# Two-layer graph network aggregating messages by gathers and one-hot matmuls

A Trainium2 kernel in raw Bass, and a series of changes to it. Each change is traced through the code, then its result is given.

Layer 0 gathers node rows, adds edge features, applies Relu, and sums messages per destination by one-hot matmuls into `agg`, which the vector engine adds into windows of `acc`. Layer 1 runs the steps of `each` on five engines: one stream gathers `table` rows and sums them into `agg`, while another builds one-hot chunks `hi_hot` and `key_hot`, multiplies them into `built`, copies these to `counts`, and applies them to `x_parts`. The applied sums pass through `prod`, `slot_ps` and `put` before the vector engine adds them into `acc`. Many buffers have two slots, and counting semaphores such as `l_chunk`, `l_built`, `l_counts`, `l_added` and `l_moved` order writers and readers across engines. If a range test fails, `general_sums` recomputes the sums without assuming those ranges.

## The inputs

The reference program's inputs, by name, type and shape:

~~~text
x: float32 [12500, 32]
src: int32 [400000]
dst: int32 [400000]
edge_attr_32: float32 [400000, 32]
L0_gnn_eps: float32 [1]
~~~

## The kernel

This version passes the check below. Parts that the changes do not touch are left out, as marked.

~~~python
import concourse.bass as bass
from concourse import mybir
from contextlib import ExitStack
F32, BF16, F16, I32, U32 = mybir.dt.float32, mybir.dt.bfloat16, mybir.dt.float16, mybir.dt.int32, mybir.dt.uint32
ALU = mybir.AluOpType
ACT = mybir.ActivationFunctionType
AX = mybir.AxisListType
P = 128
PARTS = 3
SPAN = 8
LN_EPS = 1e-5
ROUND = 12582912.0
def build(nc, x, src, dst, edge, eps, out, table, x1):
    N, D = x.shape
    E = src.shape[0]
    J = 25
    GE = P * J
    G = E // GE
    W = P
    C = -(-N // P)
    DE = D + 1
    D3 = PARTS * D
    TAIL = N - (P - 1) * C
    JG = 17
    NC = (E // P - JG) // (J + JG)
    NG = NC + 1
    CE0 = NG * JG * P
    KEYS = C * SPAN
    HK = KEYS // 2
    CH = 5
    HT = [13, J - 13]
    HS = [n * SPAN for n in HT]
    assert G * GE == E and G % 2 == 1 and NC % 2 == 0 and NC <= P and CE0 + NC * GE == E and CE0 % GE == 0
    assert 0 < TAIL <= C and HK <= 512 and max(HS) <= P and J % CH == 0 and J - 1 <= C
    with ExitStack() as ctx:
        def allocators(stack):
            return (lambda name, shape, dt=F32: stack.enter_context(nc.sbuf_tensor(name, shape, dt)),
                    lambda name: stack.enter_context(nc.psum_tensor(name, [P, 512], F32)))
        sb, pb = allocators(ctx)
        def sem(name):
            return ctx.enter_context(nc.semaphore(name))
        iota_i = sb("iota_i", [P, P], I32)
        iota = sb("iota", [P, P])
        iota_b = sb("iota_b", [P, P], BF16)
        col_i = sb("col_i", [P, 1], I32)
        col = sb("col", [P, 1])
        low_i = sb("low_i", [P, 2], I32)
        low = sb("low", [P, 2])
        ident = sb("ident", [P, P])
        fold = sb("fold", [D3, D])
        ones = sb("ones", [P, 1])
        zero_bf = sb("zero_bf", [P, P], BF16)
        eps_t = sb("eps_t", [P, 1])
        ln_eps = sb("ln_eps", [P, 1])
        acc = sb("acc", [D3, P * C + W])
        r_out = sb("r_out", [P, C])
        r_in = sb("r_in", [P, C])
        x_parts = sb("x_parts", [P, C, D3], BF16)
        hi_all = sb("hi_all", [P, J, NC])
        key_all = sb("key_all", [P, J, NC])
# ... lines 61 to 79 left out
            def __init__(self, s):
                self.s, self.n = s, 0
            def __call__(self, ins):
                ins.then_inc(self.s, 1)
                self.n += 1
                return self.n
        V, A, PE = Tally(s_v), Tally(s_a), Tally(s_pe)
        def last_dim(ap, n):
            return ap.unsqueeze(2).to_broadcast([ap.shape[0], ap.shape[1], n])
        def tiles_of(ap, n):
            return ap.unsqueeze(1).to_broadcast([P, n, P])
        def load_indices(sp, g, n, src_d, dst_d, base_d, s):
            e0, ne = g * (n * P), n * P
            sp.dma_start(src_d, src[bass.ds(e0, ne)].rearrange("(p j) -> p j", p=P)).then_inc(s, 16)
            sp.dma_start(dst_d, dst[bass.ds(e0, ne)].rearrange("(p j) -> p j", p=P)).then_inc(s, 16)
            if base_d is not None:
                sp.dma_start(base_d, dst[bass.ds(e0, 1)].unsqueeze(0).to_broadcast([P, 1])).then_inc(s, 16)
        def load_edges(sp, g, edge_d, s):
            e0 = g * GE
            sp.dma_start(edge_d.rearrange("p j d -> p (j d)"),
                         edge[bass.ds(e0, GE), :].rearrange("(p j) d -> p (j d)", p=P)).then_inc(s, 16)
        def gathers(gp, n, nodes, rows_d, src_d, s):
            for j in range(n):
                gp.indirect_dma_start(
                    rows_d[:, j, :], None, nodes,
                    bass.IndirectOffsetOnAxis(ap=src_d[:, j:j + 1].bitcast(U32), axis=0),
                ).then_inc(s, 16)
        first_layer = ctx.enter_context(ExitStack())
        x_0 = first_layer.enter_context(nc.sbuf_tensor("x_0", [P, C, D], F32))
        with nc.Block() as block:
            @block.gpsimd
            def _(gp):
                gp.iota(iota_i[:, :], [[1, P]], base=0, channel_multiplier=0).then_inc(s_const, 1)
                gp.iota(col_i[:, :], [[0, 1]], base=0, channel_multiplier=1).then_inc(s_const, 1)
            @block.vector
            def _(ve):
                V(ve.memset(zero_bf[:, :], 0.0))
                V(ve.memset(ones[:, :], 1.0))
                V(ve.memset(ln_eps[:, :], LN_EPS))
                ve.wait_ge(s_const, 2)
                V(ve.tensor_copy(iota[:, :], iota_i[:, :]))
                V(ve.tensor_copy(iota_b[:, :], iota_i[:, :]))
                V(ve.tensor_copy(col[:, :], col_i[:, :]))
                V(ve.tensor_scalar(low_i[:, 0:1], col_i[:, :], D - 1, None, ALU.bitwise_and))
                n = V(ve.tensor_scalar(low_i[:, 1:2], col_i[:, :], SPAN - 1, None, ALU.bitwise_and))
                ve.wait_ge(s_v, n)
                V(ve.tensor_scalar(ident[:, :], iota[:, :], col[:, 0:1], None, ALU.is_equal))
                n = V(ve.tensor_copy(low[:, :], low_i[:, :]))
                ve.wait_ge(s_v, n)
                V(ve.tensor_scalar(fold[:, :], iota[0:D3, 0:D], low[0:D3, 0:1], None, ALU.is_equal))
        n_const = V.n
        def layer_0():
            turns = G // 2
            def both(engine, step):
                with engine.Fori(0, turns) as i:
                    for slot in range(2):
                        step(i, slot, i * 2 + slot)
                step(turns, 0, G - 1)
            with ExitStack() as own:
                sb, pb = allocators(own)
                src_t = sb("src_t", [P, 2, J], I32)
                dst_t = sb("dst_t", [P, 2, J], I32)
                base_t = sb("base_t", [P, 2, 1], I32)
# ... lines 143 to 166 left out
                VG = 10
                TB = 512 // NC
                ROUNDS = [(what, t, min(TB, J - t)) for what in range(2) for t in range(0, J, TB)]
                def prepare_dve(ve):
                    def after(ins):
                        ve.wait_ge(s_v, V(ins))
                    V(ve.memset(x_0[:, :, :], 0.0))
                    V(ve.memset(msg[:, :, D:DE], 1.0))
# ... lines 175 to 198 left out
                def prepare_pe(te):
                    te.wait_ge(s_v, n_keys)
                    for k, (what, t, m) in enumerate(ROUNDS):
                        if k >= 2:
# ... lines 203 to 206 left out
                        PE(last)
                    te.wait_ge(s_v, n_bad)
                    for h in range(2):
                        te.matmul(misc[0:HS[h], h * NC:(h + 1) * NC], pick[:, h, 0:HS[h]], first[:, :], start=True, stop=True)
                    PE(te.matmul(misc[0:1, 2 * NC:2 * NC + 1], bad[:, :], ones[0:NC, :], start=True, stop=True))
                with nc.Block() as block:
                    @block.vector
                    def _(ve):
                        nonlocal n_keys, n_bad, v0
                        n_keys, _, n_bad = prepare_dve(ve)
                        v0 = V.n
                        def step(i, slot, g):
                            v = g * VG + v0
                            ve.wait_ge(s_in[slot], (i + 1) * 64)
                            ve.tensor_scalar(rel[:, :], dst_t[:, slot, :], base_t[:, slot, 0:1], None, ALU.subtract).then_inc(s_v, 1)
                            base = ve.value_load(dst_t[0:1, slot, 0:1], min_val=0, max_val=N - 1)
                            ve.tensor_scalar(quot[:, :], src_t[:, slot, :], 0.5 - C / 2, 1.0 / C, ALU.add, ALU.mult).then_inc(s_v, 1)
                            ve.wait_ge(s_v, v + 2)
                            ve.tensor_scalar(s_hi[:, :], quot[:, :], ROUND, ROUND, ALU.add, ALU.subtract).then_inc(s_v, 1)
                            ve.wait_ge(s_v, v + 3)
                            ve.scalar_tensor_tensor(s_lo[:, :], s_hi[:, :], -float(C), src_t[:, slot, :], ALU.mult, ALU.add).then_inc(s_v, 1)
                            ve.tensor_tensor(hi_hot[:, :, :], tiles_of(iota[:, :], J), last_dim(s_hi[:, :], P), ALU.is_equal).then_inc(s_v, 1)
                            ve.wait_ge(s_v, v + 4)
                            ve.tensor_tensor(lo_hot[:, :, :], tiles_of(iota[:, :], J)[:, :, 0:C], last_dim(s_lo[:, :], C), ALU.is_equal).then_inc(s_v, 1)
                            ve.tensor_tensor(dst_hot[:, :, :], tiles_of(iota[:, :], J), last_dim(rel[:, :], W), ALU.is_equal).then_inc(s_v, 1)
                            ve.wait_ge(s_rows[slot], (i + 1) * (16 * J))
                            ve.tensor_tensor(edge_t[:, slot, :, :], edge_t[:, slot, :, :], rows[:, slot, :, :], ALU.add).then_inc(s_v, 1)
                            ve.wait_ge(s_agg, g + 1)
                            window = acc[0:DE, bass.ds(base, W)]
                            ve.tensor_tensor(window, window, agg[:, :], ALU.add).then_inc(s_v, 1)
                            ve.tensor_reduce(counted[D:DE, bass.ds(g, 1)], agg[D:DE, :], AX.X, ALU.add).then_inc(s_v, 1)
                        both(ve, step)
                    @block.sync
                    def _(sp):
                        def load(g, slot):
                            load_indices(sp, g, J, src_t[:, slot, :], dst_t[:, slot, :], base_t[:, slot, :], s_in[slot])
                            load_edges(sp, g, edge_t[:, slot, :, :], s_in[slot])
                        for slot in range(2):
                            load(slot, slot)
                        sp.dma_start(c_dst[:, :, :].rearrange("g j p -> g (j p)"), dst[CE0:E].rearrange("(g e) -> g e", e=GE)).then_inc(s_prep, 16)
                        sp.dma_start(c_src[:, :, :].rearrange("g j p -> g (j p)"), src[CE0:E].rearrange("(g e) -> g e", e=GE)).then_inc(s_prep, 16)
                        with nc.allow_non_contiguous_dma(reason="one index of each tile, once"):
                            sp.dma_start(first_i[:, :], dst[CE0:E].rearrange("(g j p) -> j g p", p=P, j=J)[:, :, 0]).then_inc(s_prep, 16)
                            sp.dma_start(first_g[:, :], dst[0:CE0].rearrange("(a g e) -> a g e", a=1, e=JG * P)[:, :, 0]).then_inc(s_prep, 16)
                        sp.dma_start(eps_t[:, :], eps.unsqueeze(0).to_broadcast([P, 1])).then_inc(s_x, 16)
                        sp.wait_ge(s_v, n_const + 1)
                        sp.dma_start(x_0[0:P - 1, :, :], x[0:(P - 1) * C, :].rearrange("(p c) d -> p c d", c=C)).then_inc(s_x, 16)
                        sp.dma_start(x_0[P - 1:P, 0:TAIL, :], x[(P - 1) * C:N, :].unsqueeze(0)).then_inc(s_x, 16)
                        def refill(i, slot, g):
                            sp.wait_ge(s_a, g + (len(ROUNDS) + 1))
                            load(g + 2, slot)
                        with sp.Fori(0, turns - 1) as i:
                            for slot in range(2):
                                refill(i, slot, i * 2 + slot)
                        refill(turns - 1, 0, G - 3)
                    @block.gpsimd
                    def _(gp):
                        for h in range(2):
                            gp.iota(pick_i[:, h, :], [[1, max(HT)], [0, SPAN]], base=h * HT[0], channel_multiplier=0).then_inc(s_const, 1)
                        def step(i, slot, g):
                            gp.wait_ge(s_in[slot], (i + 1) * 64)
                            gp.sem_inc(s_mark, 1)
                            gathers(gp, J, x[:, :], rows[:, slot, :, :], src_t[:, slot, :], s_rows[slot])
                        both(gp, step)
                    @block.scalar
                    def _(sc):
                        for k, (what, t, m) in enumerate(ROUNDS):
                            sc.wait_ge(s_pe, k + 1)
                            A(sc.activation((hi_all, key_all)[what][:, t:t + m, :],
                                            turn[k % 2][:, 0:m * NC].rearrange("p (t g) -> p t g", g=NC), ACT.Copy))
                        def step(i, slot, g):
                            sc.wait_ge(s_v, g * VG + (v0 + 8))
                            sc.activation(msg[:, :, 0:D], edge_t[:, slot, :, :], ACT.Relu).then_inc(s_a, 1)
                        both(sc, step)
                    @block.tensor
                    def _(te):
                        te.wait_ge(s_v, n_const)
                        te.matmul(hist[:, :], zero_bf[:, :], zero_bf[:, 0:C], start=True, stop=False)
                        prepare_pe(te)
                        def step(i, slot, g):
                            te.wait_ge(s_v, g * VG + (v0 + 6))
                            for j in range(J):
                                te.matmul(hist[:, :], hi_hot[:, j, :], lo_hot[:, j, :], start=False, stop=False)
                            te.wait_ge(s_a, g + (len(ROUNDS) + 1))
                            for j in range(J):
                                last = te.matmul(agg[:, :], msg[:, j, :], dst_hot[:, j, :], start=(j == 0), stop=(j == J - 1))
                            last.then_inc(s_agg, 1)
                        both(te, step)
                        PE(te.matmul(hist[:, :], zero_bf[:, :], zero_bf[:, 0:C], start=False, stop=True))
                V.n += VG * G
                A.n += G
                with nc.Block() as block:
                    @block.vector
                    def _(ve):
                        ve.wait_ge(s_v, V.n)
                        n = V(ve.tensor_reduce(count[D:DE, :], counted[D:DE, :], AX.X, ALU.add))
                        ve.wait_ge(s_v, n)
                        V(ve.tensor_scalar(lost[D:DE, :], count[D:DE, :], float(E), None, ALU.not_equal))
                general_sums(0, x[:, :], J, DE, (src_t, dst_t, rows, rel, dst_hot, agg), edge_t, msg)
        n_keys = n_bad = v0 = 0
        def layer_1():
            LAST = NC + 1
            def each(engine, step, last):
                step(0, 0, 0)
                step(1, 1, 0)
                with engine.Fori(0, NC // 2 - 1) as i:
                    for slot in range(2):
                        step(i * 2 + (2 + slot), slot, i + 1)
                for k in range(NC, last + 1):
                    step(k, k % 2, k // 2)
            def within(k, lo, hi):
                return not isinstance(k, int) or lo <= k <= hi
            with ExitStack() as own:
                sb, pb = allocators(own)
                src_t = sb("src_1", [P, 2, JG], I32)
                dst_t = sb("dst_1", [P, 2, JG], I32)
                base_t = sb("base_1", [P, 2, 1], I32)
                rows = sb("rows_1", [P, 2, JG, D3], BF16)
                rel = sb("rel_1", [P, JG])
                dst_hot = sb("dst_hot_1", [P, JG, W], BF16)
                reach = sb("reach", [P, 2, NG])
                ends = sb("ends", [P, 2])
                outside = sb("outside", [P, 1])
                hi_g = sb("hi_g", [P, 2, J])
                key_g = sb("key_g", [P, 2, J])
                hi_hot = sb("hi_hot_1", [P, 2, CH, P], BF16)
                key_hot = sb("key_hot", [P, 2, CH, KEYS], BF16)
                counts = sb("counts", [P, 2, C, J * SPAN], BF16)
                prod = sb("prod", [D3, J * SPAN])
                slots = sb("slots", [max(HS), 2, D])
                place_hot = sb("place_hot", [max(HS), 2, W])
                built = [own.enter_context(nc.psum_tensor(f"built{k}", [P, 2, 512], F32)) for k in range(2)]
                applied = pb("applied")[0:D3, 0:J * SPAN]
                agg = pb("agg_1")[0:D3, 0:W]
                small = pb("small")
                slot_ps = small[0:max(HS), 0:2 * D]
                put = small[0:D, 2 * D:2 * D + W]
                key_iota = sb("key_iota", [P, KEYS], F16)[:, :]
                l_in = [sem(f"l_in{k}") for k in range(2)]
                l_rows = [sem(f"l_rows{k}") for k in range(2)]
                l_hot = sem("l_hot")
                l_rel = sem("l_rel")
                l_keys = sem("l_keys")
                l_chunk = sem("l_chunk")
                l_place = sem("l_place")
                l_added = sem("l_added")
                l_moved = sem("l_moved")
                l_sum = sem("l_sum")
                l_built = sem("l_built")
                l_applied = sem("l_applied")
                l_slot = sem("l_slot")
                l_put = sem("l_put")
                l_counts = sem("l_counts")
                l_reach = sem("l_reach")
                l_prod = sem("l_prod")
                l_iota = sem("l_iota")
                iota_k = counts[:, 1, 0:SPAN, :].rearrange("p a b -> p (a b)")[:, 0:2 * KEYS].bitcast(I32)
                def counts_of(slot, t):
                    return (counts[:, slot, :, t * SPAN:(t + 1) * SPAN].rearrange("p (h c) d -> p h c d", h=2),
                            built[(slot + t) % 2][:, :, 0:HK].rearrange("p h (c d) -> p h c d", d=SPAN))
                with nc.Block() as block:
                    @block.sync
                    def _(sp):
                        def step(g, slot, use):
                            if within(g, 2, NG):
                                sp.wait_ge(l_rows[slot], use * (16 * JG))
                                sp.wait_ge(l_hot, g - 1)
                            load_indices(sp, g, JG, src_t[:, slot, :], dst_t[:, slot, :], base_t[:, slot, :], l_in[slot])
                        each(sp, step, NG - 1)
                    @block.gpsimd
                    def _(gp):
                        gp.iota(iota_k, [[1, KEYS]], base=0, channel_multiplier=0).then_inc(l_iota, 1)
                        def step(g, slot, use):
                            gp.wait_ge(l_in[slot], (use + 1) * 48)
                            gp.sem_inc(s_mark, 1)
                            if within(g, 2, NG):
                                gp.wait_ge(l_sum, g - 1)
                                gp.sem_inc(s_mark, 1)
                            gathers(gp, JG, table[:, :], rows[:, slot, :, :], src_t[:, slot, :], l_rows[slot])
                        each(gp, step, NG - 1)
                    @block.vector
                    def _(ve):
                        ve.wait_ge(l_iota, 1)
                        ve.tensor_copy(key_iota, iota_k).then_inc(l_iota, 1)
                        ve.wait_ge(l_iota, 2)
                        ve.sem_inc(l_moved, 1)
                        def step(k, slot, use):
# ... lines 394 to 397 left out
                            HJ = JG // 2
                            def dst_hots(j0, j1):
                                return ve.tensor_tensor(dst_hot[:, j0:j1, :], tiles_of(iota_b[:, :], j1 - j0),
                                                        last_dim(rel[:, j0:j1], W), ALU.is_equal)
                            def chunk(q):
                                if not building:
                                    return
                                r = (slot + q) % 2
                                if not (isinstance(k, int) and k * J + q * CH < 2 * CH):
                                    ve.wait_ge(l_built, k * J + (q * CH - CH))
                                ve.tensor_tensor(hi_hot[:, r, :, :], tiles_of(iota_b[:, :], CH), last_dim(hi_g[:, slot, q * CH:(q + 1) * CH], P), ALU.is_equal)
                                for t in range(CH):
                                    last = ve.tensor_scalar(key_hot[:, r, t, :], key_iota, key_g[:, slot, q * CH + t:q * CH + t + 1], None, ALU.is_equal)
                                last.then_inc(l_chunk, 1)
                            if building:
                                ve.tensor_copy(hi_g[:, slot, :], hi_all[:, :, bass.ds(k, 1)].squeeze(2)).then_inc(l_keys, 1)
                                ve.tensor_copy(key_g[:, slot, :], key_all[:, :, bass.ds(k, 1)].squeeze(2)).then_inc(l_keys, 1)
                                ve.wait_ge(l_keys, k * 2 + 2)
                            chunk(0)
                            if hot:
                                if within(k, 1, NG - 1):
                                    ve.wait_ge(l_hot, k)
                                ve.wait_ge(l_in[slot], (use + 1) * 48)
                                ve.tensor_scalar(rel[:, :], dst_t[:, slot, :], base_t[:, slot, 0:1], None, ALU.subtract).then_inc(l_rel, 1)
                            if adding:
                                base = ve.value_load(first_g[0:1, bass.ds(k - 1, 1)], min_val=0, max_val=N - 1)
                                ve.wait_ge(l_sum, k)
                                if within(k, 2, NG):
                                    ve.wait_ge(l_moved, k - 1)
                                window = acc[:, bass.ds(base, W)]
                                ve.tensor_tensor(window, window, agg[:, :], ALU.add).then_inc(l_added, 1)
                            if hot:
                                ve.wait_ge(l_rel, k + 1)
                                ve.tensor_reduce(reach[:, 0:1, bass.ds(k, 1)].squeeze(2), rel[:, :], AX.X, ALU.max).then_inc(l_reach, 1)
                                ve.tensor_reduce(reach[:, 1:2, bass.ds(k, 1)].squeeze(2), rel[:, :], AX.X, ALU.min).then_inc(l_reach, 1)
                            chunk(1)
                            if hot:
                                dst_hots(0, HJ)
                            chunk(2)
                            if placing:
                                for h in range(2):
                                    ve.tensor_scalar(place_hot[0:HS[h], h, :], iota[0:HS[h], :], place[0:HS[h], h, bass.ds(k - 2, 1)], None, ALU.is_equal)
                                ve.wait_ge(l_slot, k - 1)
                                for h in range(2):
                                    last = ve.tensor_copy(slots[0:HS[h], h, :], slot_ps[0:HS[h], h * D:(h + 1) * D])
                                last.then_inc(l_place, 1)
                            chunk(3)
                            if hot:
                                dst_hots(HJ, JG).then_inc(l_hot, 1)
                            chunk(4)
                            if placing:
                                first = ve.value_load(first_i[0:1, bass.ds(k - 2, 1)], min_val=0, max_val=N - 1)
                                ve.wait_ge(l_put, k - 1)
                                ve.wait_ge(l_added, k if within(k, 2, NG) else NG)
                                window = acc[0:D, bass.ds(first, W)]
                                ve.tensor_tensor(window, window, put, ALU.add).then_inc(l_moved, 1)
                        each(ve, step, LAST)
                    @block.scalar
                    def _(sc):
                        def step(k, slot, use):
                            if within(k, 0, NC - 1):
                                for t in range(J):
                                    if t == 0 and within(k, 2, NC - 1):
                                        sc.wait_ge(l_applied, k - 1)
                                    sc.wait_ge(l_built, k * J + (t + 1))
                                    sc.activation(*counts_of(slot, t), ACT.Copy).then_inc(l_counts, 1)
                            if within(k, 1, NC):
                                sc.wait_ge(l_applied, k)
                                if within(k, 2, NC):
                                    sc.wait_ge(l_slot, k - 1)
                                sc.activation(prod[:, :], applied[:, :], ACT.Copy).then_inc(l_prod, 1)
                        each(sc, step, LAST)
                    @block.tensor
                    def _(te):
                        def step(k, slot, use):
                            other = 1 - slot
                            other_use = use + slot
                            gathered = within(k, 1, NG)
                            building = within(k, 0, NC - 1)
                            applying = within(k, 1, NC)
                            placing = within(k, 2, NC + 1)
                            for t in range(J):
                                if building:
                                    r = (slot + t // CH) % 2
                                    if t % CH == 0:
                                        te.wait_ge(l_chunk, k * (J // CH) + (t // CH + 1))
                                    if not (isinstance(k, int) and k * J + t < 2):
                                        te.wait_ge(l_counts, k * J + (t - 1))
                                    for h in range(2):
                                        last = te.matmul(built[(slot + t) % 2][:, h, 0:HK], hi_hot[:, r, t % CH, :],
                                                         key_hot[:, r, t % CH, h * HK:(h + 1) * HK], start=True, stop=True)
                                    last.then_inc(l_built, 1)
                                if gathered and t == 0:
                                    te.wait_ge(l_rows[other], other_use * (16 * JG))
                                    te.wait_ge(l_hot, k)
                                    if within(k, 2, NG):
                                        te.wait_ge(l_added, k - 1)
                                    for j in range(JG):
                                        last = te.matmul(agg[:, :], rows[:, other, j, :], dst_hot[:, j, :], start=(j == 0), stop=(j == JG - 1))
                                    last.then_inc(l_sum, 1)
                                if applying and t > 0:
                                    if t == 1:
                                        te.wait_ge(l_counts, k * J)
                                        if within(k, 2, NC):
                                            te.wait_ge(l_prod, k - 1)
                                    for c in range(C * (t - 1) // (J - 1), C * t // (J - 1)):
                                        last = te.matmul(applied[:, :], x_parts[:, c, :], counts[:, other, c, :], start=(c == 0), stop=(c == C - 1))
                                    if t == J - 1:
                                        last.then_inc(l_applied, 1)
                                if placing and t == 4:
                                    te.wait_ge(l_prod, k - 1)
                                    te.wait_ge(l_moved, k - 1)
                                    for h in range(2):
                                        last = te.matmul(slot_ps[0:HS[h], h * D:(h + 1) * D], prod[:, h * HS[0]:h * HS[0] + HS[h]],
                                                         fold[:, :], start=True, stop=True)
                                    last.then_inc(l_slot, 1)
                                if placing and t == 18:
                                    te.wait_ge(l_place, k - 1)
                                    for h in range(2):
                                        last = te.matmul(put, slots[0:HS[h], h, :], place_hot[0:HS[h], h, :], start=(h == 0), stop=(h == 1))
                                    last.then_inc(l_put, 1)
                        each(te, step, LAST)
                with nc.Block() as block:
                    @block.vector
                    def _(ve):
                        ve.wait_ge(l_reach, 2 * NG)
                        V(ve.tensor_reduce(ends[:, 0:1], reach[:, 0, :], AX.X, ALU.max))
                        ve.wait_ge(s_v, V(ve.tensor_reduce(ends[:, 1:2], reach[:, 1, :], AX.X, ALU.min)))
                        ve.wait_ge(s_v, V(ve.tensor_scalar(outside[:, :], ends[:, 0:1], float(W - 1), None, ALU.is_gt)))
                        V(ve.scalar_tensor_tensor(outside[:, :], ends[:, 1:2], 0.0, outside[:, :], ALU.is_lt, ALU.add))
                        ve.wait_ge(s_pe, PE.n + 1)
                        V(ve.scalar_tensor_tensor(lost1[:, :], small[0:1, 0:1], 0.0, lost1[:, :], ALU.is_gt, ALU.max))
                    @block.tensor
                    def _(te):
                        te.wait_ge(s_v, V.n - 1)
                        PE(te.matmul(small[0:1, 0:1], outside[:, :], ones[:, :], start=True, stop=True))
                general_sums(1, table[:, :], CH, D3, (src_t, dst_t, rows, rel, dst_hot, agg), None, None)
        def general_sums(layer, nodes, n, M, buffers, edge_t, msg):
# ... lines 536 to 540 left out
            B = 2 if layer == 0 else 1
            IN = 48 if layer == 0 else 32
            VT = B + 3 * C
            with nc.Block() as block:
                def when_lost(engine):
                    engine.wait_ge(s_v, v0)
                    said = engine.value_load(lost[D:DE, 0:1], min_val=0, max_val=1)
                    if layer == 1:
                        said = said + engine.value_load(lost1[:, :], min_val=0, max_val=1)
                    return engine.If(said > 0)
                @block.sync
                def _(sp):
                    with when_lost(sp):
                        with sp.Fori(0, groups) as g:
                            sp.wait_ge(g_v, g * VT + 1)
                            load_indices(sp, g, n, src_t[:, 0, 0:n], dst_t[:, 0, 0:n], None, g_in)
                            if layer == 0:
                                load_edges(sp, g, edge_t[:, 0, :, :], g_in)
                @block.gpsimd
                def _(gp):
                    with when_lost(gp):
                        with gp.Fori(0, groups) as g:
                            gp.wait_ge(g_in, (g + 1) * IN)
                            gp.sem_inc(s_mark, 1)
                            gathers(gp, n, nodes, rows[:, 0, :, :], src_t[:, 0, :], g_rows)
                @block.vector
                def _(ve):
                    with when_lost(ve):
                        ve.memset(acc[:, :], 0.0).then_inc(g_v, 1)
                        with ve.Fori(0, groups) as g:
                            v = g * VT + 1
                            ve.wait_ge(g_in, (g + 1) * IN)
                            ve.tensor_copy(rel[:, 0:n], dst_t[:, 0, 0:n]).then_inc(g_v, 1)
                            if layer == 0:
                                ve.wait_ge(g_rows, (g + 1) * (16 * n))
                                ve.tensor_tensor(edge_t[:, 0, :, :], edge_t[:, 0, :, :], rows[:, 0, :, :], ALU.add).then_inc(g_v, 1)
                            with ve.Fori(0, C) as w:
                                u = v + B + w * 3
                                ve.wait_ge(g_v, u)
                                ve.tensor_tensor(dst_hot[:, 0:n, :], tiles_of(iota[:, :], n), last_dim(rel[:, 0:n], W), ALU.is_equal).then_inc(g_v, 1)
                                ve.wait_ge(g_v, u + 1)
                                ve.tensor_scalar(rel[:, 0:n], rel[:, 0:n], float(W), None, ALU.subtract).then_inc(g_v, 1)
                                ve.wait_ge(g_pe, g * C + w + 1)
                                window = acc[0:M, bass.ds(w * W, W)]
                                ve.tensor_tensor(window, window, agg[0:M, :], ALU.add).then_inc(g_v, 1)
                if layer == 0:
                    @block.scalar
                    def _(sc):
                        with when_lost(sc):
                            with sc.Fori(0, groups) as g:
                                sc.wait_ge(g_v, g * VT + 3)
                                sc.activation(msg[:, :, 0:D], edge_t[:, 0, :, :], ACT.Relu).then_inc(g_a, 1)
                @block.tensor
                def _(te):
                    with when_lost(te):
                        with te.Fori(0, groups) as g:
                            if layer == 0:
                                te.wait_ge(g_a, g + 1)
                            else:
                                te.wait_ge(g_rows, (g + 1) * (16 * n))
                            te.sem_inc(s_mark, 1)
                            with te.Fori(0, C) as w:
                                te.wait_ge(g_v, g * VT + w * 3 + (B + 2))
                                for j in range(n):
                                    lhs = msg[:, j, :] if layer == 0 else rows[:, 0, j, :]
                                    last = te.matmul(agg[0:M, :], lhs, dst_hot[:, j, :], start=(j == 0), stop=(j == n - 1))
                                last.then_inc(g_pe, 1)
        def in_steps(steps):
            tallies = {"vector": V, "scalar": A, "tensor": PE}
# ... lines 610 to 614 left out
            with nc.Block() as block:
                for engine, register in (("vector", block.vector), ("scalar", block.scalar),
# ... lines 617 to 620 left out
                    @register
                    def _(eng, mine=mine, engine=engine):
                        for _, name, after, issue in mine:
                            for a in after:
                                eng.wait_ge(*done[a])
                            if engine in tallies:
                                tallies[engine](issue(eng))
                            else:
                                issue(eng)
        def finish(layer, x_n):
            K, TC = (DE, 14) if layer == 0 else (D3, 5)
            rounds = [(c, min(TC, C - c)) for c in range(0, C, TC)]
            CUT = -(-len(rounds) // 2)
            with ExitStack() as own:
# ... lines 635 to 643 left out
                steps = []
                def add(engine, name, after, issue):
                    steps.append((engine, name, after, issue))
                def turned(te, k):
                    c0, n = rounds[k]
                    for t in range(n):
                        c = c0 + t
                        last = te.transpose(turn[k % 4][:, t * K:(t + 1) * K], acc[0:K, c:c + (P - 1) * C + 1:C], ident[0:K, 0:K])
                    return last
# ... lines 653 to 663 left out
                for h, (c0, c1, last_round) in enumerate(parts):
                    def wide(ap, c0=c0, c1=c1):
                        return ap[:, c0:c1].unsqueeze(2).to_broadcast([P, c1 - c0, D])
                    def of(t, c0=c0, c1=c1):
                        return t[:, c0:c1, 0:D]
                    def cols(t, c0=c0, c1=c1):
                        return t[:, c0:c1]
                    q = []
                    def step(engine, name, after, issue, h=h, q=q):
                        q.append((engine, f"{name} {'ab'[h]}", [f"{a} {'ab'[h]}" if isinstance(a, str) else f"{a[0]}" for a in after], issue))
                    last_sums = (f"sums {last_round}",)
# ... lines 675 to 699 left out
                            def cut(c0=c0, c1=c1, n=n):
                                return x_parts[:, c0:c1, n * D:(n + 1) * D]
# ... lines 702 to 718 left out
                    def ready(ve):
                        ve.wait_ge(s_x, 48)
                        return ve.tensor_scalar(eps_t[:, :], eps_t[:, :], 2.0, None, ALU.add)
# ... lines 722 to 725 left out
                    def ready(ve):
                        ve.wait_ge(s_x, 64)
                        return ve.memset(scale[:, :], 1.0)
# ... lines 729 to 739 left out
                def all_stored(sp, n=stored[0]):
                    sp.wait_ge(s_out, n)
# ... lines 742 to 744 left out
        hist = first_layer.enter_context(nc.psum_tensor("hist", [P, 512], F32))[:, 0:C]
# ... lines 746 to 749 left out
        with nc.sbuf_tensor("x_1", [P, C, D], F32) as x_1:
            finish(1, x_1)
_INS = ['x', 'src', 'dst', 'edge_attr_32', 'L0_gnn_eps']
def kernel(**inputs):
# ... lines 754 to 759 left out
    for name in _INS:
        a = _np.ascontiguousarray(inputs[name])
        arrays[f"in_{name}"] = a
        args.append(nc.dram_tensor(f"in_{name}", a.shape, _mybir.dt.from_np(a.dtype), kind="ExternalInput").ap())
    n, d = inputs['x'].shape
    out = nc.dram_tensor("out", (n, d), _mybir.dt.float32, kind="ExternalOutput").ap()
    padded = -(-n // P) * P
    table = nc.dram_tensor("table", (padded, PARTS * d), _mybir.dt.bfloat16, kind="Internal").ap()
    x1 = nc.dram_tensor("x1", (padded, d), _mybir.dt.float32, kind="Internal").ap()
# ... lines 769 to 772 left out
~~~

## The check

Each version is built for the chip and then run in the instruction-level simulator with its race detector on. The run must end, and the outputs must be finite and agree with the reference within bounds. A version can fail by a data race (a PSUM bank conflict among them), a semaphore race, a deadlock, NaN or inf, wrong values, a read of memory that it has not written, or a refusal by the build. The simulator fills memory that was never written with NaN and refuses most reads of bytes that still belong to an earlier tile.

## Change 1, to the kernel above

~~~diff
--- before.py
+++ after.py
@@ -7,7 +7,7 @@
 AX = mybir.AxisListType
 P = 128
 PARTS = 3
-SPAN = 8
+SPAN = 7
 LN_EPS = 1e-5
 ROUND = 12582912.0
 def build(nc, x, src, dst, edge, eps, out, table, x1):
@@ -21,16 +21,16 @@
     DE = D + 1
     D3 = PARTS * D
     TAIL = N - (P - 1) * C
-    JG = 17
-    NC = (E // P - JG) // (J + JG)
-    NG = NC + 1
+    JG = 16
+    NG = 3 * J
+    NC = G - NG * JG // J
     CE0 = NG * JG * P
     KEYS = C * SPAN
     HK = KEYS // 2
     CH = 5
     HT = [13, J - 13]
     HS = [n * SPAN for n in HT]
-    assert G * GE == E and G % 2 == 1 and NC % 2 == 0 and NC <= P and CE0 + NC * GE == E and CE0 % GE == 0
+    assert G * GE == E and G % 2 == 1 and NC <= P and C % 2 == 0 and CE0 + NC * GE == E and CE0 % GE == 0
     assert 0 < TAIL <= C and HK <= 512 and max(HS) <= P and J % CH == 0 and J - 1 <= C
     with ExitStack() as ctx:
         def allocators(stack):
@@ -44,7 +44,7 @@
         iota_b = sb("iota_b", [P, P], BF16)
         col_i = sb("col_i", [P, 1], I32)
         col = sb("col", [P, 1])
-        low_i = sb("low_i", [P, 2], I32)
+        high = sb("high", [P, 2])
         low = sb("low", [P, 2])
         ident = sb("ident", [P, P])
         fold = sb("fold", [D3, D])
@@ -120,11 +120,14 @@
                 V(ve.tensor_copy(iota[:, :], iota_i[:, :]))
                 V(ve.tensor_copy(iota_b[:, :], iota_i[:, :]))
                 V(ve.tensor_copy(col[:, :], col_i[:, :]))
-                V(ve.tensor_scalar(low_i[:, 0:1], col_i[:, :], D - 1, None, ALU.bitwise_and))
-                n = V(ve.tensor_scalar(low_i[:, 1:2], col_i[:, :], SPAN - 1, None, ALU.bitwise_and))
+                for q, m in enumerate((D, SPAN)):
+                    n = V(ve.tensor_scalar(high[:, q:q + 1], col_i[:, :], 0.5 - m / 2, 1.0 / m, ALU.add, ALU.mult))
                 ve.wait_ge(s_v, n)
+                n = V(ve.tensor_scalar(high[:, :], high[:, :], ROUND, ROUND, ALU.add, ALU.subtract))
                 V(ve.tensor_scalar(ident[:, :], iota[:, :], col[:, 0:1], None, ALU.is_equal))
-                n = V(ve.tensor_copy(low[:, :], low_i[:, :]))
+                ve.wait_ge(s_v, n)
+                for q, m in enumerate((D, SPAN)):
+                    n = V(ve.scalar_tensor_tensor(low[:, q:q + 1], high[:, q:q + 1], -float(m), col[:, :], ALU.mult, ALU.add))
                 ve.wait_ge(s_v, n)
                 V(ve.tensor_scalar(fold[:, :], iota[0:D3, 0:D], low[0:D3, 0:1], None, ALU.is_equal))
         n_const = V.n
@@ -305,14 +308,15 @@
                 general_sums(0, x[:, :], J, DE, (src_t, dst_t, rows, rel, dst_hot, agg), edge_t, msg)
         n_keys = n_bad = v0 = 0
         def layer_1():
-            LAST = NC + 1
+            LAST = max(NC + 1, NG)
+            pairs = min(NC, NG) // 2 - 1
             def each(engine, step, last):
                 step(0, 0, 0)
                 step(1, 1, 0)
-                with engine.Fori(0, NC // 2 - 1) as i:
+                with engine.Fori(0, pairs) as i:
                     for slot in range(2):
                         step(i * 2 + (2 + slot), slot, i + 1)
-                for k in range(NC, last + 1):
+                for k in range(2 + 2 * pairs, last + 1):
                     step(k, k % 2, k // 2)
             def within(k, lo, hi):
                 return not isinstance(k, int) or lo <= k <= hi
@@ -335,10 +339,11 @@
                 prod = sb("prod", [D3, J * SPAN])
                 slots = sb("slots", [max(HS), 2, D])
                 place_hot = sb("place_hot", [max(HS), 2, W])
-                built = [own.enter_context(nc.psum_tensor(f"built{k}", [P, 2, 512], F32)) for k in range(2)]
+                built = [own.enter_context(nc.psum_tensor(f"built{k}", [P, 2, 512], F32)) for k in range(3)]
                 applied = pb("applied")[0:D3, 0:J * SPAN]
-                agg = pb("agg_1")[0:D3, 0:W]
-                small = pb("small")
+                shared = pb("shared")
+                agg = shared[0:D3, 0:W]
+                small = shared[:, W:512]
                 slot_ps = small[0:max(HS), 0:2 * D]
                 put = small[0:D, 2 * D:2 * D + W]
                 key_iota = sb("key_iota", [P, KEYS], F16)[:, :]
@@ -360,10 +365,13 @@
                 l_reach = sem("l_reach")
                 l_prod = sem("l_prod")
                 l_iota = sem("l_iota")
-                iota_k = counts[:, 1, 0:SPAN, :].rearrange("p a b -> p (a b)")[:, 0:2 * KEYS].bitcast(I32)
+                iota_k = dst_hot[:, :, :].rearrange("p j w -> p (j w)")[:, 0:2 * KEYS].bitcast(I32)
+                RING = [t % 3 for t in range(J - 1)] + [1]
+                def since(t):
+                    return next(d for d in range(1, J) if RING[(t - d) % J] == RING[t])
                 def counts_of(slot, t):
                     return (counts[:, slot, :, t * SPAN:(t + 1) * SPAN].rearrange("p (h c) d -> p h c d", h=2),
-                            built[(slot + t) % 2][:, :, 0:HK].rearrange("p h (c d) -> p h c d", d=SPAN))
+                            built[RING[t]][:, :, 0:HK].rearrange("p h (c d) -> p h c d", d=SPAN))
                 with nc.Block() as block:
                     @block.sync
                     def _(sp):
@@ -481,10 +489,10 @@
                                     r = (slot + t // CH) % 2
                                     if t % CH == 0:
                                         te.wait_ge(l_chunk, k * (J // CH) + (t // CH + 1))
-                                    if not (isinstance(k, int) and k * J + t < 2):
-                                        te.wait_ge(l_counts, k * J + (t - 1))
+                                    if not (isinstance(k, int) and k * J + t < since(t)):
+                                        te.wait_ge(l_counts, k * J + (t + 1 - since(t)))
                                     for h in range(2):
-                                        last = te.matmul(built[(slot + t) % 2][:, h, 0:HK], hi_hot[:, r, t % CH, :],
+                                        last = te.matmul(built[RING[t]][:, h, 0:HK], hi_hot[:, r, t % CH, :],
                                                          key_hot[:, r, t % CH, h * HK:(h + 1) * HK], start=True, stop=True)
                                     last.then_inc(l_built, 1)
                                 if gathered and t == 0:
~~~

The change sets SPAN to 7 and JG to 16, resizes NG and NC, computes low by rounded division, moves iota_k into dst_hot, cycles three built buffers through RING, and puts agg and small in one bank, shared. Two things are to be checked: whether te's matmuls into shared never overlap vector accesses to agg, slot_ps or put, and whether since(t) makes te wait for the last read of built[RING[t]].

`pb("shared")` is one 2 KiB bank; `agg` is its columns 0 to 127 and `slot_ps` starts at column 128, both from partition 0. The Trainium skill (PSUM — Partial Sum Buffer) demands a semaphore between a TensorE write and a VectorE read of one bank and quadrant, whatever the columns. In step k te fills `agg` at t == 0 and raises `l_sum` to k; the vector engine then reads `agg` and raises `l_added` to k.

At `if placing and t == 4:` te waits for `l_prod` and `l_moved` at k - 1. `l_prod` is the scalar engine's; `l_moved` belongs to vector step k - 1, or at k = 2 to `ve.sem_inc(l_moved, 1)`. At t == 0 te waited for `l_hot` k and `l_added` k - 1, both from step k - 1, and for chunk(0), issued before the addition. Nothing covers step k's read of `agg`.

`since(t)` is 4, 2, 4 for t = 0, 1, 2, then 3, and 2 at t = 24, so `l_counts` names the previous copy of that buffer. Rotation holds; the `slot_ps` write can collide with the `agg` read.

Verdict: it fails with a data race.

Result: the version failed with a data race.

~~~text
PsumBankConflict: PSUM bank conflict (core 0): PE WRITE(shared) and the earlier DVE READ(shared) both use PSUM bank 7, partitions 0-31, and nothing orders them: the earlier instruction is DVE instruction #1402 and engine PE is only synchronized with DVE instructions through #1400. Two engines may not access one 2048-byte PSUM bank within the same 32-partition quadrant at the same time, reads included and whether or not their bytes overlap (here partitions 0-95 on DVE and 0-90 on PE): the bank is one single-ported RAM per partition and the hardware does not arbitrate. On trn2 the NEFF runs to completion and NRT reports TRAINIUM_NC_ERROR_TYPE_PSUM_COLLISION (NRT_EXEC_COMPLETED_WITH_ERR, code 1004), a colliding read can return corrupted data and a colliding Activation or DVE write is mostly dropped; measured for every pairing of a PE write, an Activation read or write and a DVE read or write in one block, clean across quadrants and across banks. Order the two with a semaphore wait, or put them on different banks. (neuron-cc's scheduler fences such pairs, in a pass concourse does not run; Tile serializes the accesses to each PSUM bank.)
[cut]
~~~

## Change 2, to the kernel above

~~~diff
--- before.py
+++ after.py
@@ -44,7 +44,7 @@
         iota_b = sb("iota_b", [P, P], BF16)
         col_i = sb("col_i", [P, 1], I32)
         col = sb("col", [P, 1])
-        low_i = sb("low_i", [P, 2], I32)
+        high = sb("high", [P, 2])
         low = sb("low", [P, 2])
         ident = sb("ident", [P, P])
         fold = sb("fold", [D3, D])
@@ -120,11 +120,14 @@
                 V(ve.tensor_copy(iota[:, :], iota_i[:, :]))
                 V(ve.tensor_copy(iota_b[:, :], iota_i[:, :]))
                 V(ve.tensor_copy(col[:, :], col_i[:, :]))
-                V(ve.tensor_scalar(low_i[:, 0:1], col_i[:, :], D - 1, None, ALU.bitwise_and))
-                n = V(ve.tensor_scalar(low_i[:, 1:2], col_i[:, :], SPAN - 1, None, ALU.bitwise_and))
+                for q, m in enumerate((D, SPAN)):
+                    n = V(ve.tensor_scalar(high[:, q:q + 1], col_i[:, :], 0.5 - m / 2, 1.0 / m, ALU.add, ALU.mult))
                 ve.wait_ge(s_v, n)
+                n = V(ve.tensor_scalar(high[:, :], high[:, :], ROUND, ROUND, ALU.add, ALU.subtract))
                 V(ve.tensor_scalar(ident[:, :], iota[:, :], col[:, 0:1], None, ALU.is_equal))
-                n = V(ve.tensor_copy(low[:, :], low_i[:, :]))
+                ve.wait_ge(s_v, n)
+                for q, m in enumerate((D, SPAN)):
+                    n = V(ve.scalar_tensor_tensor(low[:, q:q + 1], high[:, q:q + 1], -float(m), col[:, :], ALU.mult, ALU.add))
                 ve.wait_ge(s_v, n)
                 V(ve.tensor_scalar(fold[:, :], iota[0:D3, 0:D], low[0:D3, 0:1], None, ALU.is_equal))
         n_const = V.n
@@ -305,7 +308,8 @@
                 general_sums(0, x[:, :], J, DE, (src_t, dst_t, rows, rel, dst_hot, agg), edge_t, msg)
         n_keys = n_bad = v0 = 0
         def layer_1():
-            LAST = NC + 1
+            LAST = max(NC + 1, NG)
+            pairs = min(NC, NG) // 2 - 1
             def each(engine, step, last):
                 step(0, 0, 0)
                 step(1, 1, 0)
@@ -419,6 +423,7 @@
                                     ve.wait_ge(l_hot, k)
                                 ve.wait_ge(l_in[slot], (use + 1) * 48)
                                 ve.tensor_scalar(rel[:, :], dst_t[:, slot, :], base_t[:, slot, 0:1], None, ALU.subtract).then_inc(l_rel, 1)
+                            chunk(1)
                             if adding:
                                 base = ve.value_load(first_g[0:1, bass.ds(k - 1, 1)], min_val=0, max_val=N - 1)
                                 ve.wait_ge(l_sum, k)
@@ -492,6 +497,7 @@
                                     te.wait_ge(l_hot, k)
                                     if within(k, 2, NG):
                                         te.wait_ge(l_added, k - 1)
+                                        te.wait_ge(l_moved, k - 1)
                                     for j in range(JG):
                                         last = te.matmul(agg[:, :], rows[:, other, j, :], dst_hot[:, j, :], start=(j == 0), stop=(j == JG - 1))
                                     last.then_inc(l_sum, 1)
@@ -504,8 +510,9 @@
                                         last = te.matmul(applied[:, :], x_parts[:, c, :], counts[:, other, c, :], start=(c == 0), stop=(c == C - 1))
                                     if t == J - 1:
                                         last.then_inc(l_applied, 1)
-                                if placing and t == 4:
+                                if placing and t == 7:
                                     te.wait_ge(l_prod, k - 1)
+                                    te.wait_ge(l_added, k if gathered else NG)
                                     te.wait_ge(l_moved, k - 1)
                                     for h in range(2):
                                         last = te.matmul(slot_ps[0:HS[h], h * D:(h + 1) * D], prod[:, h * HS[0]:h * HS[0] + HS[h]],
~~~

The change computes low by rounded division, adds a chunk(1) call before the addition into acc, adds te waits on l_moved and l_added, and moves the slot_ps matmuls to t == 7. Two things are to be checked: whether l_chunk counts match finished hi_hot and key_hot chunks that are not rewritten while te reads them, and whether the added te waits form no cycle with the vector engine's waits.

`chunk(1)` now stands before `if adding:` and still stands after the two reach reductions. Each call writes `hi_hot[:, r, :, :]` and five `key_hot` rows, then adds one to `l_chunk`. In step 0 both calls have r = 1, and `k * J + q * CH` is 5, below 10, so neither waits for `l_built`. No vector line between them waits for `l_chunk`, the only semaphore the first call raises; `ve.wait_ge(l_rel, k + 1)` is met by the subtraction issued before that call. The second write of `hi_hot` is therefore unordered after the first.

The repeated values are equal, so that rewrite alone would not change the result. The count would: `l_chunk` gains 6 per step against `J // CH` = 5, so te's wait for 3 at t == 10 can be met before chunk(2) writes. The rewrite precedes chunk(2) and is met first.

The added waits close no circle: `l_moved` k - 1 needs `l_put` k - 2, raised at t == 18 of te's step k - 1, and `l_added` k needs `l_sum` k, raised at t == 0. The unordered rewrite of `hi_hot` remains.

Verdict: it fails with a data race.

Result: the version failed with a data race.

~~~text
RaceCondition: Single-core race (core 0)
WRITE(hi_hot_1) without proper synchronization with prior op WRITE(hi_hot_1) which is DVE instruction #1327, but this WRITE is only synchronized with DVE instructions through #1326.
Prior Instruction I-1822 : DVE TensorTensor out=[dt.bfloat16@hi_hot_1_set+640:[[1280, 128], [1, 640]]] in=[dt.bfloat16@iota_b_set:[[128, 128], [0, 5], [1, 128]], dt.float32@hi_g_set+5:[[50, 128], [1, 5], [0, 128]]] op=AluOpType.is_equal 
Current Instruction I-1831 : DVE TensorTensor out=[dt.bfloat16@hi_hot_1_set+640:[[1280, 128], [1, 640]]] in=[dt.bfloat16@iota_b_set:[[128, 128], [0, 5], [1, 128]], dt.float32@hi_g_set+5:[[50, 128], [1, 5], [0, 128]]] op=AluOpType.is_equal 
~~~

## Change 3, to the kernel above

~~~diff
--- before.py
+++ after.py
@@ -7,7 +7,7 @@
 AX = mybir.AxisListType
 P = 128
 PARTS = 3
-SPAN = 8
+SPAN = 7
 LN_EPS = 1e-5
 ROUND = 12582912.0
 def build(nc, x, src, dst, edge, eps, out, table, x1):
@@ -30,7 +30,7 @@
     CH = 5
     HT = [13, J - 13]
     HS = [n * SPAN for n in HT]
-    assert G * GE == E and G % 2 == 1 and NC % 2 == 0 and NC <= P and CE0 + NC * GE == E and CE0 % GE == 0
+    assert G * GE == E and G % 2 == 1 and NC <= P and C % 2 == 0 and CE0 + NC * GE == E and CE0 % GE == 0
     assert 0 < TAIL <= C and HK <= 512 and max(HS) <= P and J % CH == 0 and J - 1 <= C
     with ExitStack() as ctx:
         def allocators(stack):
@@ -44,7 +44,7 @@
         iota_b = sb("iota_b", [P, P], BF16)
         col_i = sb("col_i", [P, 1], I32)
         col = sb("col", [P, 1])
-        low_i = sb("low_i", [P, 2], I32)
+        high = sb("high", [P, 2])
         low = sb("low", [P, 2])
         ident = sb("ident", [P, P])
         fold = sb("fold", [D3, D])
@@ -120,11 +120,14 @@
                 V(ve.tensor_copy(iota[:, :], iota_i[:, :]))
                 V(ve.tensor_copy(iota_b[:, :], iota_i[:, :]))
                 V(ve.tensor_copy(col[:, :], col_i[:, :]))
-                V(ve.tensor_scalar(low_i[:, 0:1], col_i[:, :], D - 1, None, ALU.bitwise_and))
-                n = V(ve.tensor_scalar(low_i[:, 1:2], col_i[:, :], SPAN - 1, None, ALU.bitwise_and))
+                for q, m in enumerate((D, SPAN)):
+                    n = V(ve.tensor_scalar(high[:, q:q + 1], col_i[:, :], 0.5 - m / 2, 1.0 / m, ALU.add, ALU.mult))
                 ve.wait_ge(s_v, n)
+                n = V(ve.tensor_scalar(high[:, :], high[:, :], ROUND, ROUND, ALU.add, ALU.subtract))
                 V(ve.tensor_scalar(ident[:, :], iota[:, :], col[:, 0:1], None, ALU.is_equal))
-                n = V(ve.tensor_copy(low[:, :], low_i[:, :]))
+                ve.wait_ge(s_v, n)
+                for q, m in enumerate((D, SPAN)):
+                    n = V(ve.scalar_tensor_tensor(low[:, q:q + 1], high[:, q:q + 1], -float(m), col[:, :], ALU.mult, ALU.add))
                 ve.wait_ge(s_v, n)
                 V(ve.tensor_scalar(fold[:, :], iota[0:D3, 0:D], low[0:D3, 0:1], None, ALU.is_equal))
         n_const = V.n
@@ -305,14 +308,15 @@
                 general_sums(0, x[:, :], J, DE, (src_t, dst_t, rows, rel, dst_hot, agg), edge_t, msg)
         n_keys = n_bad = v0 = 0
         def layer_1():
-            LAST = NC + 1
+            LAST = max(NC + 1, NG)
+            pairs = min(NC, NG) // 2 - 1
             def each(engine, step, last):
                 step(0, 0, 0)
                 step(1, 1, 0)
-                with engine.Fori(0, NC // 2 - 1) as i:
+                with engine.Fori(0, pairs) as i:
                     for slot in range(2):
                         step(i * 2 + (2 + slot), slot, i + 1)
-                for k in range(NC, last + 1):
+                for k in range(2 + 2 * pairs, last + 1):
                     step(k, k % 2, k // 2)
             def within(k, lo, hi):
                 return not isinstance(k, int) or lo <= k <= hi
@@ -360,7 +364,7 @@
                 l_reach = sem("l_reach")
                 l_prod = sem("l_prod")
                 l_iota = sem("l_iota")
-                iota_k = counts[:, 1, 0:SPAN, :].rearrange("p a b -> p (a b)")[:, 0:2 * KEYS].bitcast(I32)
+                iota_k = dst_hot[:, :, :].rearrange("p j w -> p (j w)")[:, 0:2 * KEYS].bitcast(I32)
                 def counts_of(slot, t):
                     return (counts[:, slot, :, t * SPAN:(t + 1) * SPAN].rearrange("p (h c) d -> p h c d", h=2),
                             built[(slot + t) % 2][:, :, 0:HK].rearrange("p h (c d) -> p h c d", d=SPAN))
~~~

The change sets SPAN to 7, computes low by rounded division instead of a bit mask, derives the loop bounds of each from NC and NG, and places iota_k in dst_hot. Two things are to be checked: whether iota_k fits in dst_hot and is copied to key_iota before dst_hots writes there, and whether low holds the exact remainders by D and SPAN on every partition.

`dst_hot` holds JG * W = 17 * 128 = 2176 bf16 elements per partition. `iota_k` takes 2 * KEYS = 14 * C of them; C is even and `HK <= 512` bounds 7 * C / 2, so C is at most 146 and `iota_k` at most 2044. `gp.iota` raises `l_iota` to 1; the vector engine waits for 1, copies into `key_iota`, raises it to 2 and waits for 2 before entering `each`, where both `dst_hots` calls stand. The copy has finished before the first write, and F16 holds the values, at most 1021, exactly.

For p = a * m + b, `high` is first a + (b + 0.5 - m / 2) / m. The fraction stays at least 1 / (2 * m) short of a half: 1/14 for SPAN, and at least 1/84 for D, since `D3` partitions limit D to 42. Fp32 error is far smaller, so adding and subtracting `ROUND` gives a. `-float(m)` times a plus `col` is exactly b, and `s_v` waits separate the three stages.

NG is NC + 1 and NC is unchanged, even by the replaced assertion, so `pairs` gives `each` its earlier bounds.

Verdict: it passes the check.

Result: the version passed the check.

## Change 4, on top of change 3

~~~diff
--- before.py
+++ after.py
@@ -30,7 +30,7 @@
     CH = 5
     HT = [13, J - 13]
     HS = [n * SPAN for n in HT]
-    assert G * GE == E and G % 2 == 1 and NC <= P and C % 2 == 0 and CE0 + NC * GE == E and CE0 % GE == 0
+    assert G * GE == E and G % 2 == 1 and NC % 2 == 0 and NC <= P and CE0 + NC * GE == E and CE0 % GE == 0
     assert 0 < TAIL <= C and HK <= 512 and max(HS) <= P and J % CH == 0 and J - 1 <= C
     with ExitStack() as ctx:
         def allocators(stack):
@@ -339,10 +339,11 @@
                 prod = sb("prod", [D3, J * SPAN])
                 slots = sb("slots", [max(HS), 2, D])
                 place_hot = sb("place_hot", [max(HS), 2, W])
-                built = [own.enter_context(nc.psum_tensor(f"built{k}", [P, 2, 512], F32)) for k in range(2)]
+                built = [own.enter_context(nc.psum_tensor(f"built{k}", [P, 2, 512], F32)) for k in range(3)]
                 applied = pb("applied")[0:D3, 0:J * SPAN]
-                agg = pb("agg_1")[0:D3, 0:W]
-                small = pb("small")
+                shared = pb("shared")
+                agg = shared[0:D3, 0:W]
+                small = shared[:, W:512]
                 slot_ps = small[0:max(HS), 0:2 * D]
                 put = small[0:D, 2 * D:2 * D + W]
                 key_iota = sb("key_iota", [P, KEYS], F16)[:, :]
@@ -365,9 +366,12 @@
                 l_prod = sem("l_prod")
                 l_iota = sem("l_iota")
                 iota_k = dst_hot[:, :, :].rearrange("p j w -> p (j w)")[:, 0:2 * KEYS].bitcast(I32)
+                RING = [t % 3 for t in range(J - 1)] + [1]
+                def since(t):
+                    return next(d for d in range(1, J) if RING[(t - d) % J] == RING[t])
                 def counts_of(slot, t):
                     return (counts[:, slot, :, t * SPAN:(t + 1) * SPAN].rearrange("p (h c) d -> p h c d", h=2),
-                            built[(slot + t) % 2][:, :, 0:HK].rearrange("p h (c d) -> p h c d", d=SPAN))
+                            built[RING[t]][:, :, 0:HK].rearrange("p h (c d) -> p h c d", d=SPAN))
                 with nc.Block() as block:
                     @block.sync
                     def _(sp):
@@ -423,6 +427,7 @@
                                     ve.wait_ge(l_hot, k)
                                 ve.wait_ge(l_in[slot], (use + 1) * 48)
                                 ve.tensor_scalar(rel[:, :], dst_t[:, slot, :], base_t[:, slot, 0:1], None, ALU.subtract).then_inc(l_rel, 1)
+                            chunk(1)
                             if adding:
                                 base = ve.value_load(first_g[0:1, bass.ds(k - 1, 1)], min_val=0, max_val=N - 1)
                                 ve.wait_ge(l_sum, k)
@@ -434,7 +439,6 @@
                                 ve.wait_ge(l_rel, k + 1)
                                 ve.tensor_reduce(reach[:, 0:1, bass.ds(k, 1)].squeeze(2), rel[:, :], AX.X, ALU.max).then_inc(l_reach, 1)
                                 ve.tensor_reduce(reach[:, 1:2, bass.ds(k, 1)].squeeze(2), rel[:, :], AX.X, ALU.min).then_inc(l_reach, 1)
-                            chunk(1)
                             if hot:
                                 dst_hots(0, HJ)
                             chunk(2)
@@ -485,10 +489,10 @@
                                     r = (slot + t // CH) % 2
                                     if t % CH == 0:
                                         te.wait_ge(l_chunk, k * (J // CH) + (t // CH + 1))
-                                    if not (isinstance(k, int) and k * J + t < 2):
-                                        te.wait_ge(l_counts, k * J + (t - 1))
+                                    if not (isinstance(k, int) and k * J + t < since(t)):
+                                        te.wait_ge(l_counts, k * J + (t + 1 - since(t)))
                                     for h in range(2):
-                                        last = te.matmul(built[(slot + t) % 2][:, h, 0:HK], hi_hot[:, r, t % CH, :],
+                                        last = te.matmul(built[RING[t]][:, h, 0:HK], hi_hot[:, r, t % CH, :],
                                                          key_hot[:, r, t % CH, h * HK:(h + 1) * HK], start=True, stop=True)
                                     last.then_inc(l_built, 1)
                                 if gathered and t == 0:
@@ -496,6 +500,7 @@
                                     te.wait_ge(l_hot, k)
                                     if within(k, 2, NG):
                                         te.wait_ge(l_added, k - 1)
+                                        te.wait_ge(l_moved, k - 1)
                                     for j in range(JG):
                                         last = te.matmul(agg[:, :], rows[:, other, j, :], dst_hot[:, j, :], start=(j == 0), stop=(j == JG - 1))
                                     last.then_inc(l_sum, 1)
@@ -508,8 +513,9 @@
                                         last = te.matmul(applied[:, :], x_parts[:, c, :], counts[:, other, c, :], start=(c == 0), stop=(c == C - 1))
                                     if t == J - 1:
                                         last.then_inc(l_applied, 1)
-                                if placing and t == 4:
+                                if placing and t == 7:
                                     te.wait_ge(l_prod, k - 1)
+                                    te.wait_ge(l_added, k if gathered else NG)
                                     te.wait_ge(l_moved, k - 1)
                                     for h in range(2):
                                         last = te.matmul(slot_ps[0:HS[h], h * D:(h + 1) * D], prod[:, h * HS[0]:h * HS[0] + HS[h]],
~~~

The change gives built a third buffer cycled by RING, puts agg and small in one bank, shared, moves chunk(1) ahead of the addition into acc, and alters te's waits and slot_ps timing. Two things are to be checked: whether l_added and l_moved keep te's writes to shared apart from vector reads of it, and whether each built buffer is read by the scalar engine before te rewrites it.

Te's `step` writes `shared` at three points. At t == 0, `agg` waits for `l_added` k - 1 and `l_moved` k - 1. `l_moved` starts at 1 and vector step k ends by raising it to k, so this covers step k - 1's reads of `agg` and `put`. At t == 7, `slot_ps` waits for `l_added` k, which follows step k's read of `agg`. At t == 18, `put` waits for `l_place` k - 1, raised by the last copy of `slot_ps`. Vector reads wait for `l_sum`, `l_slot` and `l_put`, so every write and read alternate. Of te's step k, `l_added` k needs only `l_sum` k, raised at t == 0; chunk(0) and chunk(1), issued before the addition, wait for `l_built` no further than the tiles of step k - 1.

RING is t % 3 for t below 24, and 1 at t = 24. `since(t)` gives 4, 2, 4 for t = 0, 1, 2, then 3 through t = 23, and 2 at t = 24. Copy t of step k is number k * J + t + 1, so te's wait for `l_counts` at `k * J + (t + 1 - since(t))` names the previous reader of that buffer. In step 0 the first three tiles skip it, each being its buffer's first use.

Verdict: it passes the check.

Result: the version passed the check.

## Change 5, on top of change 4

~~~diff
--- before.py
+++ after.py
@@ -21,16 +21,16 @@
     DE = D + 1
     D3 = PARTS * D
     TAIL = N - (P - 1) * C
-    JG = 17
-    NC = (E // P - JG) // (J + JG)
-    NG = NC + 1
+    JG = 16
+    NG = 3 * J
+    NC = G - NG * JG // J
     CE0 = NG * JG * P
     KEYS = C * SPAN
     HK = KEYS // 2
     CH = 5
     HT = [13, J - 13]
     HS = [n * SPAN for n in HT]
-    assert G * GE == E and G % 2 == 1 and NC % 2 == 0 and NC <= P and CE0 + NC * GE == E and CE0 % GE == 0
+    assert G * GE == E and G % 2 == 1 and NC <= P and C % 2 == 0 and CE0 + NC * GE == E and CE0 % GE == 0
     assert 0 < TAIL <= C and HK <= 512 and max(HS) <= P and J % CH == 0 and J - 1 <= C
     with ExitStack() as ctx:
         def allocators(stack):
@@ -427,7 +427,6 @@
                                     ve.wait_ge(l_hot, k)
                                 ve.wait_ge(l_in[slot], (use + 1) * 48)
                                 ve.tensor_scalar(rel[:, :], dst_t[:, slot, :], base_t[:, slot, 0:1], None, ALU.subtract).then_inc(l_rel, 1)
-                            chunk(1)
                             if adding:
                                 base = ve.value_load(first_g[0:1, bass.ds(k - 1, 1)], min_val=0, max_val=N - 1)
                                 ve.wait_ge(l_sum, k)
~~~

The change sets JG to 16, fixes NG at 3 * J, derives NC from the remainder, replaces the even-NC assertion with an even-C one, and removes the chunk(1) call before the addition into acc. Two things are to be checked: whether the steps of each remain right when NC and NG differ, and whether every hi_hot and key_hot chunk that te reads is written and counted in l_chunk.

The assertions of both versions, with NC positive, leave G = 125, so NG = 75 and NC = 125 - 48 = 77. `pairs` is 75 // 2 - 1 = 36: `Fori` covers k = 2 to 73, where every range used with a register k holds, and Python steps follow from 74 to LAST = 78, or only 74 for the loads and gathers. Slot and use stay k % 2 and k // 2. The steps of `each` hold.

The vector step now calls chunk(0), chunk(2), chunk(3) and chunk(4). In step 0, chunk(0) writes r = 0 and raises `l_chunk` to 1. Te consumes tiles 0 to 4 and raises `l_built` to 5. That is the wait of chunk(2), which writes r = (0 + 2) % 2 = 0 again and raises `l_chunk` to 2.

At t == 5 te waits for `l_chunk` at 0 + (1 + 1) = 2, which chunk(2) has met, and reads `hi_hot[:, 1, 0, :]`. The first writer of r = 1 is chunk(3), which waits for `l_built` at 10, that is, for tiles 5 to 9 themselves. Te reads a half of `hi_hot` that layer 1 has not written.

Verdict: it reads memory that it has not written, or goes out of bounds.

Result: the version read memory that it had not written, or went out of bounds.

~~~text
RuntimeError: Attempt to read data for sbuf tensor hi_hot_1 (id: 74) accessed memory that's potentially conflicting with
  - sums0 (line 37, 
~~~
